# Multi-query attention, rotary grouped-query attention, then routed expert feed-forward, batch by batch

A Trainium2 kernel in raw Bass, and a series of changes to it. Each change is traced through the code, then its result is given.

The kernel runs eight batches of 256 rows through two attention phases, `step_a` and `step_b`, and then through eight routed experts in groups of 512 rows. Each engine has its own instruction stream. `pipeline` shifts the stages "P", "M", "S" and "T" against each other, so one step works on several batches at once. In the attention phases the banks of `ps_pm` and `ps_o` are handed around in rings of two: `pm_full` and `st_full` announce a filled bank, and `pm_free` and `st_free` announce a drained one. Weights and tables are loaded once and counted 16 per transfer on `w_in`, `wb_in` and `wc_in`, while `x` is loaded into `x_all` and counted on `x_in`. All ordering between engines and transfers comes from explicit semaphore waits.

## The inputs

The reference program's inputs, by name, type and shape:

~~~text
L0_attn_x: float32 [8, 256, 128]
L0_attn_Wq: float32 [128, 128]
L0_attn_bq: float32 [128]
L0_attn_Wk: float32 [128, 8]
L0_attn_bk: float32 [8]
L0_attn_Wv: float32 [128, 8]
L0_attn_bv: float32 [8]
L0_attn_Wo: float32 [128, 128]
L0_attn_bo: float32 [128]
L0_ffn_g1: float32 [128]
L0_ffn_g2: float32 [128]
L0_ffn_wq: float32 [128, 1024]
L0_ffn_wk: float32 [128, 256]
L0_ffn_wv: float32 [128, 256]
L0_ffn_wo: float32 [1024, 128]
L0_ffn_router_w: float32 [128, 8]
L0_ffn_router_b: float32 [8]
L0_ffn_w1: float32 [8, 128, 256]
L0_ffn_w2: float32 [8, 128, 256]
L0_ffn_w3: float32 [8, 256, 128]
~~~

## The kernel

This version passes the check below. Parts that the changes do not touch are left out, as marked.

~~~python
from contextlib import ExitStack
import numpy as np
import concourse.bass as bass
from concourse import mybir
F32 = mybir.dt.float32
F32R = mybir.dt.float32r
BF16 = mybir.dt.bfloat16
ALU = mybir.AluOpType
ACT = mybir.ActivationFunctionType
AX = mybir.AxisListType
P = 128
NB, T, C = 8, 256, 128
NT = T // P
NTILES = NB * NT
H = 16
DA = C // H
DB = 64
HKV = 4
G = H // HKV
E, HID = 8, 256
CAP = NB * T // E
EPS_LN, EPS_RMS = 1e-5, 1e-6
NEG = -1e30
NG = 512
QA = DA * (H + 1)
QB = (H + HKV) * DB
DIAG0, OFF, DIAG1 = 0, 1, 2
BLOCKS = {DIAG0: (0, 0), OFF: (0, 1), DIAG1: (1, 1)}
CHUNKS = [(DIAG0, 0), (DIAG0, 1), (OFF, 0), (DIAG1, 0), (OFF, 1), (DIAG1, 1)]
NCH = len(CHUNKS)
PM_A = [("P", "xT")] + [("M", f"m{i}") for i in range(6)] + [("P", "qkv")] \
    + [("M", f"m{i}") for i in range(6, 12)] + [("M", "nmT"), ("P", "qT"), ("P", "kT0"), ("P", "kT1")]
ST_A = [("S", "pv0"), ("T", "wo0"), ("T", "wo1"), ("S", "pv1")]
PM_B = [("M", f"m{i}") for i in range(4)] + [("P", "xT"), ("M", "m4"), ("M", "m5"), ("M", "m6"), ("M", "m7")] \
# ... lines 35 to 37 left out
ST_B = [("S", f"pv{i}") for i in range(6)] + [("T", "wo0"), ("T", "wo1"), ("S", "pv6"), ("S", "pv7"),
                                              ("T", "xfT"), ("T", "lg")]
AHEAD = {"P": 2, "M": 1, "S": 0, "T": -1}
FULL = 1
# ... lines 42 to 45 left out
    def active(self, step):
        return [use for stage, use in self.order if 0 <= step + AHEAD[stage] < NB]
# ... lines 48 to 51 left out
    def bank(self, step, use):
        return self.index(step, use)[0] % 2
    def full(self, step, use):
        fixed, more = self.index(step, use)
        return more * len(self.order) + (fixed + 1)
# ... lines 57 to 59 left out
    def total(self):
        return self.before + NB * len(self.order)
RING_PM_A, RING_ST_A = Ring(PM_A), Ring(ST_A)
RING_PM_B, RING_ST_B = Ring(PM_B, RING_PM_A.total()), Ring(ST_B, RING_ST_A.total())
def consts():
    pos = np.arange(T, dtype=np.float32).reshape(NT, P)
    def freq(d, n):
        return (np.float32(1.0) / np.float32(10000.0) ** (np.arange(0, d, 2, dtype=np.float32) / np.float32(d)))
# ... lines 68 to 78 left out
    iota = np.tile(np.arange(E, dtype=np.float32), (P, 1))
    f = np.concatenate([np.eye(P), rot, iota, E - iota, np.ones((P, P))], 1).astype(np.float32)
    add_row = np.eye(P)
    add_row[0] = 1.0
    by_query = np.where(p[None, :] > p[:, None], NEG, 0.0)
    by_key = by_query.T.copy()
    b = np.concatenate([np.eye(P), add_row, by_query, by_key, np.ones((P, P)), tri], 1)
    return f, b.astype(np.float32).astype(np.dtype("bfloat16"))
ROT = NT * DA * 2 + NT * DB * 2
CF_ID, CF_ROT, CF_IOTA, CF_DOWN, CF_ONES = 0, P, P + ROT, P + ROT + E, P + ROT + 2 * E
CF = CF_ONES + P
CB_ID, CB_ADD, CB_QMASK, CB_KMASK, CB_ONES, CB_TRI = (P * i for i in range(6))
CB = 6 * P
WB_IN = 16 * 8
CHAIN_A, CHAIN_B = 2 * NT + 4, 2 + 4
R96 = 3 * 4 * DA
HK = HID // P
GT = NG // P
NGROUPS = NB * T // NG
CHAIN_F = 2 * GT + 3 + 3 * 4
W_IN = 16 * (3 + 2 + 3 + 4 * DA + 1)
def build(nc, x, Wq, bq, Wk, bk, Wv, bv, Wo, bo, g1, g2, wq, wk, wv, wo, router_w, router_b,
          w1, w2, w3, cf, cb, out):
    with ExitStack() as ctx:
        inv_dram = nc.dram_tensor("inv_dram", (2 * H, P), F32, kind="Internal").ap()
        def sb(name, shape, dt=F32):
            return ctx.enter_context(nc.sbuf_tensor(name, shape, dt))
        def psum(name, shape):
            return ctx.enter_context(nc.psum_tensor(name, shape, F32))
        def sem(name):
            return ctx.enter_context(nc.semaphore(name))
# ... lines 110 to 210 left out
        down_full = sem("down_full")
        acc0_in, acc_in = sem("acc0_in"), sem("acc_in")
        chain_f, fin_in = sem("chain_f"), sem("fin_in")
        inv_sb = sem("inv_sb")
        oTa = oT[:, 0, 0, 0:2, :].rearrange("p g c -> p (g c)")
        def groups(eng, body):
            body(0)
            with eng.Fori(1, NGROUPS) as j:
                body(j)
        w_in = sem("w_in")
        wb_in = sem("wb_in")
        wc_in = sem("wc_in")
        x_in = sem("x_in")
        prep = sem("prep")
        zeroed = sem("zeroed")
        pm_full, st_full = sem("pm_full"), sem("st_full")
        pm_free = [sem("pm_free0"), sem("pm_free1")]
        st_free = [sem("st_free0"), sem("st_free1")]
        sc_full = sem("sc_full")
# ... lines 230 to 256 left out
        def tiles(ap, n):
            return ap[:, bass.ds(n * NT, NT), :]
        def emptied(eng, ring, step, use):
            free = pm_free if ring in (RING_PM_A, RING_PM_B) else st_free
            eng.wait_ge(free[ring.bank(step, use)], ring.freed(step, use) + 1)
        def some(value):
            return not isinstance(value, int) or value > 0
        def pipeline(eng, step):
            def one(s, u):
                step(s, u, {x for x, a in AHEAD.items() if not isinstance(s, int) or 0 <= s + a < NB})
            for s in range(-2, FULL):
                one(s, s % 2)
            with eng.Fori(0, (NB - 2 - FULL) // 2) as j:
                one(2 * j + FULL, FULL % 2)
                one(2 * j + (FULL + 1), 1 - FULL % 2)
            for s in range(FULL + 2 * ((NB - 2 - FULL) // 2), NB + 1):
                one(s, s % 2)
        block = ctx.enter_context(nc.Block())
        @block.sync
        def _(sp):
            nc.sync.dma_start(cft[:, :], cf).then_inc(w_in, 16)
            nc.sync.dma_start(wa_raw[:, 0:C], Wq).then_inc(w_in, 16)
            nc.sync.dma_start(wa_raw[:, C:C + DA], Wk).then_inc(w_in, 16)
            nc.sync.dma_start(wa_raw[:, C + DA:], Wv).then_inc(w_in, 16)
            nc.sync.dma_start(cbt[:, :], cb).then_inc(w_in, 16)
            for i, b in enumerate((bq, bk, bv)):
                lo = [0, C, C + DA][i]
                nc.sync.dma_start(ba_raw[:, lo:lo + b.shape[0]], b[None, :]).then_inc(w_in, 16)
            nc.sync.dma_start(boa[:, :], bo[None, :]).then_inc(w_in, 16)
            def row_of_max(ring, s):
                emptied(sp, ring, s, "nmT")
                for t in range(NT):
                    nc.sync.dma_start(nrow[0:1, :, P * t:P * (t + 1)],
                                      negmax[H * t:H * (t + 1), :]).then_inc(n_dma, 16)
            def step_a(s, u, on):
                if "M" in on:
                    row_of_max(RING_PM_A, s)
                if "S" in on:
                    emptied(sp, RING_ST_A, s, "pv1")
                    for t in range(NT):
                        for to, lo in ((ora, 0), (ords, 4 * DA)):
                            nc.sync.dma_start(to[:, P * t:P * (t + 1)], pvs[lo:lo + 4 * DA, t, :]) \
                                .then_inc(o_dma, 16)
                if "P" in on:
                    emptied(sp, RING_PM_A, s, "qT")
                    for i, part in enumerate((qh, qh, ql)):
                        nc.sync.dma_start(q96[u][4 * DA * i:4 * DA * (i + 1), :, :].bitcast(F32),
                                          part[:, :].bitcast(F32)).then_inc(q_dma, 16)
            for q in range(4):
                rows = 4 * DA
                for d in range(DA):
                    nc.sync.dma_start(woa[rows * q + 4 * d:rows * q + 4 * d + 4, :],
                                      Wo[rows * q + d:rows * (q + 1):DA, :]).then_inc(w_in, 16)
            pipeline(sp, step_a)
            def step_b(s, u, on):
                if "T" in on:
                    sp.wait_ge(inv_sb, s)
                    nc.sync.dma_start(inv_dram, sums[:, :]).then_inc(i_dma, 16)
                    sp.wait_ge(i_dma, 16 * s)
                    for b in range(2):
                        nc.sync.dma_start(oT[DB * b:DB * (b + 1)].rearrange("p t k g c -> p (t k g c)"),
                                          inv_dram[H * b:H * (b + 1), :].rearrange("(o h) c -> o (h c)", o=1)
                                          .broadcast_to([DB, H * P])) \
                            .then_inc(b_dma, 16)
                if "M" in on:
                    row_of_max(RING_PM_B, s)
                if "S" in on:
                    emptied(sp, RING_ST_B, s, "pv7")
                    for b in range(2):
                        lone = DB * (1 - b)
                        nc.sync.dma_start(sums[H * b:H * (b + 1), :],
                                          pvb[u][lone:lone + 1, b].rearrange("o t j c -> o (t j c)")) \
                            .then_inc(s_dma, 16)
            pipeline(sp, step_b)
            sp.wait_ge(oT_in, NB + NB - 1)
            nc.sync.dma_start(w1s, w1.rearrange("e c h -> c e h")).then_inc(wc_in, 16)
            nc.sync.dma_start(w2s, w2.rearrange("e c h -> c e h")).then_inc(wc_in, 16)
            sp.wait_ge(oT_in, NB + NB)
            nc.sync.dma_start(w3s, w3.rearrange("e (k p) c -> p e k c", p=P)).then_inc(wc_in, 16)
            def store(j):
                sp.wait_ge(fin_in, j + 1)
                nc.sync.dma_start(out.rearrange("b (t p) c -> p (b t) c", p=P)[:, bass.ds(j * GT, GT), :],
                                  yout[:, :, :]).then_inc(out_dma, 16)
            groups(sp, store)
            sp.wait_ge(out_dma, 16 * NGROUPS)
        @block.gpsimd
        def _(pool):
            for part in range(NB):
                nc.gpsimd.dma_start(x_all[:, NT * part:NT * (part + 1), :],
                                    x[part].rearrange("(t p) c -> p t c", p=P)).then_inc(x_in, 16)
            nc.gpsimd.memset(kz[:, :, :], 0.0).then_inc(zeroed, 1)
            for u in range(2):
                nc.gpsimd.memset(va[u][:, :, :, :, :], 0.0).then_inc(zeroed, 1)
            pool.wait_ge(zeroed, 3)
            for u in range(2):
                for q in range(4):
                    nc.gpsimd.memset(va[u][:, :, q, 1, DA * q:DA * (q + 1)], 1.0)
                nc.gpsimd.memset(vb[u][:, :, :, :], 1.0).then_inc(prep, 1)
            pool.wait_ge(w_in, W_IN)
            nc.gpsimd.tensor_copy(nrow[:, :, :].rearrange("p h (t c) -> p (h t) c", t=NT),
                                  kmask.unsqueeze(1).broadcast_to([P, H * NT, P])).then_inc(prep, 1)
            for i, (to, of) in enumerate(((wqkv[:, 0:H * DB], wq), (wqkv[:, H * DB:QB], wk), (wqkv[:, QB:], wv),
                                          (rw[:, :], router_w), (rb[:, :], router_b[None, :]),
                                          (g1b[:, :], g1[None, :].broadcast_to([P, C])),
                                          (g2b[:, :], g2[None, :].broadcast_to([P, C])),
                                          (wob[:, :, :], wo.rearrange("(j p) c -> p j c", p=P)))):
                nc.gpsimd.dma_start(to, of).then_inc(wb_in, 16)
            pool.wait_ge(x_in, 16 * NB)
            def step_a(s, u, on):
                if "P" in on:
                    n = s + 2
                    if some(n - 1):
                        pool.wait_ge(rot_in, n - 1)
                    nc.gpsimd.tensor_copy(xs[u][:, :, :], tiles(x_all, n)).then_inc(xs_in, 1)
            pipeline(pool, step_a)
            def step_b(s, u, on):
                n, m = s + 2, s - 1
                if "P" in on:
                    if some(n - 1):
                        pool.wait_ge(xn_in, n - 1)
                    nc.gpsimd.tensor_copy(xs[u][:, :, :], tiles(x1_all, n)).then_inc(xs_in, 1)
                if "T" in on:
                    pool.wait_ge(b_dma, 32 * s)
                    for b in range(2):
                        if "P" in on:
                            pool.wait_ge(xs_in, NB + n + 1)
                        else:
                            pool.wait_ge(v_in, NB)
                            pool.wait_ge(xfa_in, m)
                        for t in range(NT):
                            half = slice(DB * b, DB * (b + 1))
                            ins = nc.gpsimd.tensor_tensor(
                                oT[half, t], pvb[1 - u][half, b, t, :, :].rearrange("p k (g c) -> p k g c", g=G),
                                oT[half, t], ALU.mult)
                    ins.then_inc(oT_in, 1)
                    pool.wait_ge(oT_in, NB + s)
                def add_rotary(t):
                    for i in range(3):
                        emptied(pool, RING_PM_B, s, f"qkv{t}{i}")
                        w = 512 if i < 2 else HKV * DB
                        part = qkr[:, t, 512 * i:512 * i + w]
                        nc.gpsimd.tensor_tensor(part, part, prod[:, (3 * t + i) % 2, 0:w], ALU.add) \
                            .then_inc(add_in, 1)
                if "P" in on:
                    add_rotary(0)
                    add_rotary(1)
                if "P" in on:
                    pool.wait_ge(pm_full, RING_PM_B.full(s, "qkT00"))
                if "T" in on:
                    pool.wait_ge(xf_in, m + 1)
                    nc.gpsimd.tensor_copy(tiles(xf_all, m), xf[:, :, :])
                    emptied(pool, RING_ST_B, s, "xfT")
                    nc.gpsimd.tensor_copy(xfT_all[:, bass.ds(m * T, T)], xfT[:, :]).then_inc(xfa_in, 1)
                if "P" in on:
                    for b in range(2):
                        for t in range(NT):
                            v = qkr[:, t, QB:].rearrange("p (k b d) -> p k b d", b=2, d=DB)[:, :, b, :]
                            ins = nc.gpsimd.tensor_copy(vb[u][:, t, b::2, DB * b:DB * (b + 1)], v)
                    ins.then_inc(v_in, 1)
            pool.wait_ge(x1_in, NB)
            for u in range(2):
                nc.gpsimd.memset(kdiag[u][:, :, :, :].bitcast(F32), 0.0).then_inc(zeroed, 1)
            pipeline(pool, step_b)
        @block.tensor
        def _(pe):
            def pm(ring, s, use):
                b, f = ring.bank(s, use), ring.freed(s, use)
                if some(f):
                    pe.wait_ge(pm_free[b], f)
                return ps_pm[:, b, :]
            def st(ring, s, use):
                b, f = ring.bank(s, use), ring.freed(s, use)
                if some(f):
                    pe.wait_ge(st_free[b], f)
                return ps_o[:, b, :]
            def mask_rows(ring, s, i):
                o = pm(ring, s, f"m{i}")
                heads = 4 if i < 4 else 2
# ... lines 435 to 437 left out
                return o
            def max_rows(ring, s):
                o = pm(ring, s, "nmT")
                emptied(pe, ring, s, "m11")
                nc.tensor.transpose(o[0:NT * H, 0:P], rmax[:, :], ident).then_inc(pm_full, 1)
            def key_scores(count, c, products):
                kind, half = CHUNKS[c]
                kt, qt = BLOCKS[kind]
# ... lines 446 to 448 left out
                for b in range(2):
# ... lines 450 to 454 left out
                    if kind == OFF:
                        mm = nc.tensor.matmul(o, ones_b, row[0:1], start=False, stop=True)
                    else:
                        mm = nc.tensor.matmul(o, add_row, row, start=False, stop=True)
                mm.then_inc(sc_full, 1)
            def turn_x(ring, s, src):
                o = pm(ring, s, "xT")
                for t in range(NT):
                    mm = nc.tensor.transpose(o[:, P * t:P * (t + 1)], src[:, t, :], ident)
                mm.then_inc(pm_full, 1)
            pe.wait_ge(prep, 5)
            pe.wait_ge(w_in, W_IN)
            def step_a(s, u, on):
                n = s + 2
                def project_out():
                    if "T" in on:
                        for t in range(NT):
                            o = st(RING_ST_A, s, f"wo{t}")
                            if t == 0:
                                pe.wait_ge(oT_in, s)
                            nc.tensor.matmul(o[:, 0:C], oTa[:, P * t:P * (t + 1)], woa[:, :],
                                             start=True, stop=False)
                            nc.tensor.matmul(o[:, 0:C], ones_f[0:1], boa[:, :],
                                             start=False, stop=True).then_inc(st_full, 1)
                def scores(c):
                    if "S" in on:
                        key_scores(s, c, lambda hs, kt, qt: [(k96[u][:, hs.start // 4, P * kt:P * (kt + 1)],
                                                              q96[u][:, :, P * qt:P * (qt + 1)])])
                def values(qt):
                    if "S" in on:
                        o = st(RING_ST_A, s, f"pv{qt}")[0:8 * DA, :].rearrange("p (h t) -> p h t", h=4)
                        pe.wait_ge(probs, s * NCH + (2 if qt == 0 else NCH))
                        blocks = [(DIAG0, 0)] if qt == 0 else [(OFF, 0), (DIAG1, 1)]
                        for i, (kind, kt) in enumerate(blocks):
                            for q in range(4):
                                mm = nc.tensor.matmul(o, va[u][:, kt, q, :, :].rearrange("p k c -> p (k c)"),
                                                      pt[:, kind, 4 * q:4 * q + 4, :], start=i + q == 0,
                                                      stop=i == len(blocks) - 1 and q == 3)
                        mm.then_inc(st_full, 1)
                def project():
# ... lines 495 to 520 left out
                def maxima(lo, hi):
                    if "M" in on:
                        if lo == 0:
                            pe.wait_ge(q_dma, 48 * (s + 2))
                            if "P" not in on:
                                emptied(pe, RING_PM_A, s - 1, "kT1")
                        for i in range(lo, hi):
                            o = mask_rows(RING_PM_A, s, i)
                            q, k = (q96[1 - u][:, i, 0:P], k96[1 - u][:, :, 0:P]) if i < 4 else \
                                (q96[1 - u][:, (i - 4) // 2, P:], k96[1 - u][:, 2 * (i % 2):2 * (i % 2) + 2, :])
                            nc.tensor.matmul(o, q, k, start=False, stop=True, skip_group_check=True) \
                                .then_inc(pm_full, 1)
# ... lines 533 to 557 left out
            def step_b(s, u, on):
                n = s + 2
                def scores(c):
                    def products(hs, kt, qt):
                        hk = hs.start // G
                        half, pair = slice(DB * (hk % 2), DB * (hk % 2 + 1)), hk // 2
                        kk, qq = slice(P * kt, P * (kt + 1)), slice(P * qt, P * (qt + 1))
                        kh, kl = kdiag[u][half, pair, hk % 2, kk], klo[u][half, pair, kk]
                        qh, ql = qhi[u][half, pair::2, qq], qlo[u][half, pair::2, qq]
                        return [(kh, qh), (kl, qh), (kh, ql)]
                    if "S" in on:
                        key_scores(s + NB, c, products)
# ... lines 570 to 593 left out
                def project(t):
                    if "P" in on:
                        if t == 0:
                            emptied(pe, RING_PM_B, s, "xT")
                        for i in range(3):
                            o = pm(RING_PM_B, s, f"qkv{t}{i}")
                            nc.tensor.matmul(o, xT[u][:, P * t:P * (t + 1)], wqkv[:, 512 * i:512 * (i + 1)],
                                             start=True, stop=True).then_inc(pm_full, 1)
                def turn_qk(t):
                    for i in range(3) if "P" in on else ():
                        o = pm(RING_PM_B, s, f"qkT{t}{i}")
                        pe.wait_ge(add_in, 6 * n + (3 * t + i + 1))
                        for j in range(4 if i < 2 else 2):
                            mm = nc.tensor.transpose(o[:, P * j:P * (j + 1)],
                                                     qkr[:, t, 512 * i + P * j:512 * i + P * (j + 1)], ident)
                        mm.then_inc(pm_full, 1)
                def project_out():
                    for t in range(NT) if "T" in on else ():
                        o = st(RING_ST_B, s, f"wo{t}")
                        if t == 0:
                            pe.wait_ge(oT_in, NB + s)
                        for j in range(H // 2):
                            mm = nc.tensor.matmul(o[:, 0:C], oT[:, t, j % 2, j // 2, :], wob[:, j, :],
                                                  start=j == 0, stop=j == H // 2 - 1)
                        mm.then_inc(st_full, 1)
                if "S" in on:
                    pe.wait_ge(n_dma, 32 * (NB + s + 1))
                scores(0)
                maxima(0, 2)
                scores(1)
                maxima(2, 4)
                if "S" in on:
                    pe.wait_ge(v_in, s + 1)
                values(0, 2)
                if "P" in on:
                    pe.wait_ge(xn_in, n + 1)
                    turn_x(RING_PM_B, s, xn)
                scores(2)
                maxima(4, 6)
# ... lines 633 to 653 left out
                if "T" in on:
                    o = st(RING_ST_B, s, "lg")
                    emptied(pe, RING_ST_B, s, "xfT")
                    for t in range(NT):
                        nc.tensor.matmul(o[:, E * t:E * (t + 1)], xfT[:, P * t:P * (t + 1)], rw[:, :],
                                         start=True, stop=False)
                        mm = nc.tensor.matmul(o[:, E * t:E * (t + 1)], ones_f[0:1], rb[:, :],
                                              start=False, stop=True)
                    mm.then_inc(st_full, 1)
                turn_qk(1)
            pe.wait_ge(wb_in, WB_IN)
            pipeline(pe, step_b)
            def counts():
                pe.wait_ge(oh_in, 1)
                o = ps_o[:, 0, 0:2 * NTILES * E].rearrange("p (k t e) -> p k t e", k=2, t=NTILES)
                nc.tensor.matmul(o, tri, oh_b[:, :, :, :], start=True, stop=False, skip_group_check=True)
                for i in range(NTILES - 1):
                    mm = nc.tensor.matmul(o[:, :, i + 1:, :], cbt[:, CB_ONES:CB_ONES + P],
                                          oh_b[:, :, i, :].unsqueeze(2).broadcast_to([P, 2, NTILES - 1 - i, E]),
                                          start=False, stop=i == NTILES - 2, skip_group_check=True)
                mm.then_inc(cnt_in, 1)
            def group(j):
                xg = xfT_all[:, bass.ds(j * NG, NG)]
                def up(e):
                    for k in range(HK):
                        i = HK * e + k
                        need = j * (E * HK) + (i - 1)
                        if some(need):
                            pe.wait_ge(prod_e, need)
                        nc.tensor.matmul(ps_st[:, i % 2, 0, :], w1s[:, e, P * k:P * (k + 1)], xg, start=True, stop=True)
                        nc.tensor.matmul(ps_st[:, i % 2, 1, :], w2s[:, e, P * k:P * (k + 1)], xg,
                                         start=True, stop=True).then_inc(up_full, 1)
                def down(e):
                    pe.wait_ge(hid_in, j * (E * HK) + HK * (e + 1))
                    need = j * E + (e - 1)
                    if some(need):
                        pe.wait_ge(acc_in, need)
                    for t in range(GT):
                        for k in range(HK):
                            mm = nc.tensor.matmul(ps_pm[:, e % 2, C * t:C * (t + 1)], hid[:, e % 2, k, P * t:P * (t + 1)],
                                                  w3s[:, e, k, :], start=k == 0, stop=k == HK - 1)
                    mm.then_inc(down_full, 1)
                up(0)
                for e in range(E):
                    if e + 1 < E:
                        up(e + 1)
                    down(e)
# ... lines 701 to 705 left out
        def _(dve):
# ... lines 707 to 715 left out
            def mean_square(src, root, chain, at, var):
# ... lines 717 to 720 left out
                nc.vector.tensor_scalar(root.v[:, :], root.ss[:, :], 1.0 / C, EPS_RMS, ALU.mult, ALU.add) \
                    .then_inc(var, 1)
            dve.wait_ge(w_in, W_IN)
            for raw, to in ((wa_raw, wa), (ba_raw, ba)):
                nc.vector.tensor_copy(to[:, 0:C].rearrange("p (a d b) -> p a d b", a=4, d=DA),
                                      raw[:, 0:C].rearrange("p (a b d) -> p a d b", a=4, d=DA))
                nc.vector.tensor_copy(to[:, C:], raw[:, C:]).then_inc(prep, 1)
            dve.wait_ge(x_in, 16 * NB)
            def reduce_rows(ring, s, lo, hi, heads_of):
                for i in range(lo, hi):
                    b = ring.bank(s, f"m{i}")
                    dve.wait_ge(pm_full, ring.full(s, f"m{i}"))
                    nc.vector.tensor_reduce(heads_of(i), ps_pm[:, b, :].rearrange("p (h k) -> p h k", h=4 if i < 4 else 2),
                                            AX.X, ALU.max).then_inc(pm_free[b], 1)
            def step_a(s, u, on):
                n, m = s + 2, s - 1
                def heads(i):
                    r = rmax.rearrange("p (t a b) -> p t a b", t=NT, a=4)
                    return r[:, 0, :, i] if i < 4 else r[:, 1, 2 * (i % 2):2 * (i % 2) + 2, (i - 4) // 2]
                def maxima(lo, hi):
                    if "M" in on:
                        reduce_rows(RING_PM_A, s, lo, hi, heads)
                def rotate():
                    if "P" not in on:
                        return
                    b = RING_PM_A.bank(s, "qkv")
                    dve.wait_ge(pm_full, RING_PM_A.full(s, "qkv"))
                    src = ps_pm[:, b, 0:NT * (QA + DA)].rearrange("p (t k) -> p t k", t=NT)
                    m1, m2 = (prod[:, i, 0:NT * QA].rearrange("p (t k) -> p t k", t=NT) for i in range(2))
# ... lines 750 to 774 left out
                def split():
                    if "P" not in on:
                        return
                    b = RING_PM_A.bank(s, "qT")
                    dve.wait_ge(hi_in, n + 1)
                    for q in range(4):
# ... lines 781 to 787 left out
                    nc.vector.reciprocal(ords[:, :], ords[:, :]).then_inc(inv_in, 1)
                    dve.wait_ge(inv_in, s)
                    nc.vector.tensor_tensor(oTa, ora[:, :], ords[:, :], ALU.mult).then_inc(oT_in, 1)
                def residual():
                    if "T" not in on:
                        return
                    for t in range(NT):
                        b = RING_ST_A.bank(s, f"wo{t}")
                        dve.wait_ge(st_full, RING_ST_A.full(s, f"wo{t}"))
                        nc.vector.tensor_tensor(y[:, t, :], ps_o[:, b, 0:C], tiles(x_all, m)[:, t, :],
                                                ALU.add).then_inc(st_free[b], 1)
                    for t in range(NT):
                        emptied(dve, RING_ST_A, s, f"wo{t}")
                        nc.vector.bn_stats(stat[:, t, :], y[:, t, :]).then_inc(chain_t, 1)
                    dve.wait_ge(chain_t, CHAIN_A * m + NT)
                    nc.vector.memset(carrier[:, :], 0.0)
                    for t in range(NT):
                        nc.vector.bn_aggr(mv[:, t, :], stat[:, t, :]).then_inc(chain_t, 1)
                    dve.wait_ge(chain_t, CHAIN_A * m + 2 * NT)
                    nc.vector.tensor_scalar(root_t.v[:, :], mv[:, :, 1], EPS_LN, None, ALU.add).then_inc(var_t, 1)
                def layernorm():
                    if "T" not in on:
# ... lines 810 to 826 left out
            def step_b(s, u, on):
# ... lines 828 to 831 left out
                def maxima(lo, hi):
                    if "M" in on:
                        reduce_rows(RING_PM_B, s, lo, hi, heads)
                def rotate(t):
                    for i in range(3) if "P" in on else ():
                        b = RING_PM_B.bank(s, f"qkv{t}{i}")
                        dve.wait_ge(pm_full, RING_PM_B.full(s, f"qkv{t}{i}"))
                        at = 6 * n + (3 * t + i)
                        if some(at - 1):
# ... lines 841 to 843 left out
                        def heads(ap, lo, hi):
                            return ap.rearrange("p (h d) -> p h d", h=nh)[:, :, lo:hi]
                        def tab(k, lo, hi):
                            return rot_b[:, k, t, lo:hi].unsqueeze(1).broadcast_to([P, nh, hi - lo])
# ... lines 848 to 888 left out
                if "T" in on:
                    for t in range(NT):
                        b = RING_ST_B.bank(s, f"wo{t}")
                        dve.wait_ge(st_full, RING_ST_B.full(s, f"wo{t}"))
                        nc.vector.tensor_tensor(y[:, t, :], ps_o[:, b, 0:C], tiles(x1_all, m)[:, t, :],
                                                ALU.add).then_inc(st_free[b], 1)
# ... lines 895 to 915 left out
                split(1)
            dve.wait_ge(wb_in, WB_IN)
            pipeline(dve, step_b)
            def route():
                at = [0]
                def link(ins):
                    at[0] += 1
                    ins.then_inc(chain_r, 1)
                    dve.wait_ge(chain_r, at[0])
                def per_expert(ap):
                    return ap.unsqueeze(2).broadcast_to([P, NTILES, E])
                def per_tile(ap):
                    return ap.unsqueeze(1).broadcast_to([P, NTILES, E])
                TT, V = nc.vector.tensor_tensor, nc.vector
# ... lines 930 to 944 left out
                dve.wait_ge(e_in, 1)
                link(V.tensor_scalar(ru[:, 3], ru[:, 2], 1.0, None, ALU.add))
                link(V.reciprocal(score[:, 0], ru[:, 3]))
                link(TT(score[:, 1], ru[:, 2], score[:, 0], ALU.mult))
# ... lines 949 to 958 left out
                link(TT(fits[:, :], fits[:, :], score[:, :], ALU.mult))
                link(TT(score[:, :], score[:, :], fits[:, :], ALU.subtract))
                link(TT(wx[:, :], score[:, 0], score[:, 1], ALU.add))
                link(TT(ru[:, 1], fits[:, 0], fits[:, 1], ALU.add))
                link(TT(rt[:, 0], per_tile(iota), per_expert(ru[:, 0]), ALU.is_equal))
                link(TT(we[:, :, :], rt[:, 0], per_expert(ru[:, 1]), ALU.mult))
            def group(j):
                gt = bass.ds(j * GT, GT)
                if some(j):
                    dve.wait_ge(fin_in, j)
                for t in range(GT):
                    nc.vector.scalar_tensor_tensor(acc[:, t, :], xf_all[:, gt, :][:, t, :], wx[:, gt][:, t:t + 1],
                                                   z_all[:, gt, :][:, t, :], ALU.mult, ALU.add).then_inc(acc0_in, 1)
# ... lines 972 to 995 left out
                def link(ins, n=1):
                    k[0] += n
                    ins.then_inc(chain_f, 1)
                    if n == 1:
                        dve.wait_ge(chain_f, c0 + k[0])
                V, TT = nc.vector, nc.vector.tensor_tensor
# ... lines 1002 to 1025 left out
                ins.then_inc(fin_in, 1)
            route()
            dve.wait_ge(xfa_in, NB)
            groups(dve, group)
        @block.scalar
        def _(act):
            nc.scalar.preload_act_table_set("natural_log_exp_and_others")
            def exp_chunk(count, c, scale):
                kind, half = CHUNKS[c]
                act.wait_ge(sc_full, count * NCH + (c + 1))
                nc.scalar.activation(pt[:, kind, 8 * half:8 * half + 8, :],
                                     ps_st[:, c % 2, :, :].rearrange("p b (h t) -> p (b h) t", h=4),
                                     ACT.Exp, scale=scale).then_inc(probs, 1)
            def neg_max(ring, s, count):
                b = ring.bank(s, "nmT")
                act.wait_ge(pm_full, ring.full(s, "nmT"))
                if some(count):
                    act.wait_ge(n_dma, 32 * count)
                nc.scalar.activation(negmax[:, :], ps_pm[0:NT * H, b, 0:P], ACT.Copy, scale=-1.0) \
                    .then_inc(pm_free[b], 1)
            def turned_x(ring, s, u):
                b = ring.bank(s, "xT")
                act.wait_ge(pm_full, ring.full(s, "xT"))
                nc.scalar.activation(xT[u][:, :], ps_pm[:, b, 0:T], ACT.Copy).then_inc(pm_free[b], 1)
            def inverse_root(root, var, ln, r0, count):
                act.wait_ge(var, count)
                nc.scalar.activation(root.ln[:, :], root.v[:, :], ACT.Ln).then_inc(ln, 1)
                act.wait_ge(ln, count)
                nc.scalar.activation(root.r0[:, :], root.ln[:, :], ACT.Exp, scale=-0.5).then_inc(r0, 1)
            def step_a(s, u, on):
                n, m = s + 2, s - 1
                def high_parts():
                    if "P" in on:
                        b = RING_PM_A.bank(s, "qT")
                        act.wait_ge(pm_full, RING_PM_A.full(s, "qT"))
                        if some(n):
                            act.wait_ge(q_dma, 48 * n)
                        nc.scalar.activation(qh[:, :], ps_pm[:, b, 0:T], ACT.Copy).then_inc(hi_in, 1)
                        for i in range(2):
                            b = RING_PM_A.bank(s, f"kT{i}")
                            act.wait_ge(pm_full, RING_PM_A.full(s, f"kT{i}"))
                            nc.scalar.activation(k96[u][:, 2 * i:2 * i + 2, :],
                                                 ps_pm[0:R96, b, :].rearrange("p (a t) -> p a t", a=2),
                                                 ACT.Copy).then_inc(pm_free[b], 1)
                def take_values(qt):
                    if "S" in on:
                        b = RING_ST_A.bank(s, f"pv{qt}")
                        act.wait_ge(st_full, RING_ST_A.full(s, f"pv{qt}"))
                        if qt == 0 and "T" in on:
                            act.wait_ge(o_dma, 64 * s)
                        nc.scalar.activation(pvs[:, qt, :], ps_o[0:8 * DA, b, :], ACT.Copy).then_inc(st_free[b], 1)
                def exp(c):
                    if "S" in on:
                        exp_chunk(s, c, DA ** -0.5)
                if "P" in on:
                    turned_x(RING_PM_A, s, u)
                exp(0)
                exp(1)
                take_values(0)
                exp(2)
                exp(3)
                exp(4)
                if "T" in on:
                    inverse_root(root_t, var_t, ln_t, r0_t, m + 1)
                exp(5)
                if "M" in on:
                    neg_max(RING_PM_A, s, s + 1)
                take_values(1)
                high_parts()
            pipeline(act, step_a)
            def step_b(s, u, on):
                n, m = s + 2, s - 1
                def exp(c):
                    if "S" in on:
                        exp_chunk(s + NB, c, DB ** -0.5)
                def take_values(lo, hi):
                    for i in range(lo, hi) if "S" in on else ():
                        b = RING_ST_B.bank(s, f"pv{i}")
                        act.wait_ge(st_full, RING_ST_B.full(s, f"pv{i}"))
                        if i == 0 and some(s - 1):
                            act.wait_ge(oT_in, NB + s - 1)
                        qt, hk = i // HKV, i % HKV
                        nc.scalar.activation(pvb[u][:, hk % 2, qt, hk // 2, :], ps_o[:, b, :], ACT.Copy) \
                            .then_inc(st_free[b], 1)
                def high_parts(t):
                    for i in range(3) if "P" in on else ():
                        b = RING_PM_B.bank(s, f"qkT{t}{i}")
                        act.wait_ge(pm_full, RING_PM_B.full(s, f"qkT{t}{i}"))
                        src = ps_pm[:, b, :].rearrange("p (j t) -> p j t", j=4)
                        cols = slice(P * t, P * (t + 1))
                        if i < 2:
                            ins = nc.scalar.activation(qhi[u][:, 4 * i:4 * i + 4, cols], src, ACT.Copy)
                        else:
                            for k in range(2):
                                half = slice(DB * k, DB * (k + 1))
                                ins = nc.scalar.activation(kdiag[u][half, :, k, cols], src[half, 0:2], ACT.Copy)
                        ins.then_inc(hi_in, 1)
                exp(0)
                if "P" in on:
                    inverse_root(root_p, var_p, ln_p, r0_p, n + 1)
                exp(1)
                take_values(0, 2)
                if "P" in on:
                    turned_x(RING_PM_B, s, u)
                exp(2)
                take_values(2, 4)
                exp(3)
                take_values(4, 6)
                exp(4)
                if "T" in on:
                    inverse_root(root_t, var_t, ln_t, r0_t, NB + m + 1)
                exp(5)
                if "M" in on:
                    neg_max(RING_PM_B, s, NB + s + 1)
                take_values(6, 8)
                if "T" in on:
                    b = RING_ST_B.bank(s, "xfT")
                    act.wait_ge(st_full, RING_ST_B.full(s, "xfT"))
                    if some(m):
                        act.wait_ge(xfa_in, m)
                    nc.scalar.activation(xfT[:, :], ps_o[:, b, 0:T], ACT.Copy).then_inc(st_free[b], 1)
                high_parts(0)
                high_parts(1)
            act.wait_ge(zeroed, 5)
            pipeline(act, step_b)
            def group(j):
                def copy(i):
                    act.wait_ge(up_full, j * (E * HK) + (i + 1))
                    need = j * (E * HK) + (i - 1)
                    if some(need):
                        act.wait_ge(prod_e, need)
                    nc.scalar.activation(asb[:, i % 2, :], ps_st[:, i % 2, 0, :], ACT.Copy).then_inc(a_in, 1)
                def gelu(i):
                    act.wait_ge(prod_e, j * (E * HK) + (i + 1))
                    need = j * E + (i // HK - 1)
                    if i % HK == 0 and some(need):
                        act.wait_ge(down_full, need)
                    nc.scalar.activation(hid[:, i // HK % 2, i % HK, :], gated[:, i % 2, :], ACT.Gelu).then_inc(hid_in, 1)
                copy(0)
                for i in range(E * HK):
                    if i + 1 < E * HK:
                        copy(i + 1)
                    gelu(i)
# ... lines 1169 to 1172 left out
_NAMES = ["L0_attn_x", "L0_attn_Wq", "L0_attn_bq", "L0_attn_Wk", "L0_attn_bk", "L0_attn_Wv", "L0_attn_bv",
          "L0_attn_Wo", "L0_attn_bo", "L0_ffn_g1", "L0_ffn_g2", "L0_ffn_wq", "L0_ffn_wk", "L0_ffn_wv",
          "L0_ffn_wo", "L0_ffn_router_w", "L0_ffn_router_b", "L0_ffn_w1", "L0_ffn_w2", "L0_ffn_w3"]
def kernel(**inputs):
# ... lines 1177 to 1181 left out
    for name, a in [(n, inputs[n]) for n in _NAMES] + [("table_f32", cf), ("table_bf16", cb)]:
        a = np.ascontiguousarray(a)
        arrays[f"in_{name}"] = a
        args.append(nc.dram_tensor(f"in_{name}", a.shape, mybir.dt.from_np(a.dtype), kind="ExternalInput").ap())
    args.append(nc.dram_tensor("out_0", (NB, T, C), F32, kind="ExternalOutput").ap())
# ... lines 1187 to 1190 left out
~~~

## The check

Each version is built for the chip and then run in the instruction-level simulator with its race detector on. The run must end, and the outputs must be finite and agree with the reference within bounds. A version can fail by a data race (a PSUM bank conflict among them), a semaphore race, a deadlock, NaN or inf, wrong values, a read of memory that it has not written, or a refusal by the build. The simulator fills memory that was never written with NaN and refuses most reads of bytes that still belong to an earlier tile.

## Change 1, to the kernel above

~~~diff
--- before.py
+++ after.py
@@ -725,7 +725,6 @@
                 nc.vector.tensor_copy(to[:, 0:C].rearrange("p (a d b) -> p a d b", a=4, d=DA),
                                       raw[:, 0:C].rearrange("p (a b d) -> p a d b", a=4, d=DA))
                 nc.vector.tensor_copy(to[:, C:], raw[:, C:]).then_inc(prep, 1)
-            dve.wait_ge(x_in, 16 * NB)
             def reduce_rows(ring, s, lo, hi, heads_of):
                 for i in range(lo, hi):
                     b = ring.bank(s, f"m{i}")
~~~

The change removes the vector engine's wait for `x_in` to reach `16 * NB`, which stood ahead of its attention pipeline. Two things are to be checked: whether the reads of `x_all` in `residual` remain ordered after all eight loads through the `x_in` wait in `pool` and the semaphores up to `st_full`, and whether every vector instruction ahead of `residual` depends on no part of `x_all` still being loaded.

The pool queue issues eight loads into `x_all`, each adding 16 to `x_in`, and stops at `pool.wait_ge(x_in, 16 * NB)` ahead of its pipeline. Eight times 16 is 128, so that wait passes only with every load landed. The first copy into `xs`, which raises `xs_in`, comes after it and brings `x` into the attention. The kernel above is clean under the race detector, so batch 0's transposes in `turn_x`, in step -2, follow that copy. `residual` first runs in step 1, because "T" is -1 in `AHEAD`. Its reads stand behind `st_full` from the `wo` matmuls, later on the same tensor queue. The Trainium skill's page "PSUM — Partial Sum Buffer" states that matmuls complete in program order, so all eight loads precede the reads.

Ahead of `residual`, the printed vector instructions read `wa_raw` and `ba_raw` behind `w_in`, PSUM banks behind `pm_full`, and `ora` with `ords`. None has `x_all` as an operand. Both vector increments of `prep` already stood before the removed line, so the tensor engine's start is unchanged.

Verdict: it passes the check.

Result: the version passed the check.

## Change 2, on top of change 1

~~~diff
--- before.py
+++ after.py
@@ -220,7 +220,8 @@
         w_in = sem("w_in")
         wb_in = sem("wb_in")
         wc_in = sem("wc_in")
-        x_in = sem("x_in")
+        wo_in = sem("wo_in")
+        x0_in, x_in = sem("x0_in"), sem("x_in")
         prep = sem("prep")
         zeroed = sem("zeroed")
         pm_full, st_full = sem("pm_full"), sem("st_full")
@@ -304,9 +305,9 @@
                                           part[:, :].bitcast(F32)).then_inc(q_dma, 16)
             for q in range(4):
                 rows = 4 * DA
-                for d in range(DA):
-                    nc.sync.dma_start(woa[rows * q + 4 * d:rows * q + 4 * d + 4, :],
-                                      Wo[rows * q + d:rows * (q + 1):DA, :]).then_inc(w_in, 16)
+                nc.sync.dma_start(woa[rows * q:rows * (q + 1), :],
+                                  Wo[rows * q:rows * (q + 1), :].rearrange("(h d) c -> d h c", d=DA)) \
+                    .then_inc(wo_in, 16)
             pipeline(sp, step_a)
             def step_b(s, u, on):
                 if "T" in on:
@@ -472,6 +473,7 @@
                             o = st(RING_ST_A, s, f"wo{t}")
                             if t == 0:
                                 pe.wait_ge(oT_in, s)
+                            pe.wait_ge(wo_in, 64)
                             nc.tensor.matmul(o[:, 0:C], oTa[:, P * t:P * (t + 1)], woa[:, :],
                                              start=True, stop=False)
                             nc.tensor.matmul(o[:, 0:C], ones_f[0:1], boa[:, :],
~~~

The change loads `woa` with four rearranged transfers counted on a new semaphore `wo_in`, adds a wait for it in `project_out`, and declares `x0_in`. Two things are to be checked: whether the transfers still counted on `w_in` add up to the `W_IN` that the engines wait for, and whether each rearranged transfer puts the rows of `Wo` into `woa` in the order `oTa` expects.

The transfers that still end in `.then_inc(w_in, 16)` are `cft`, three into `wa_raw`, `cbt`, three into `ba_raw`, and `boa`. Nine times 16 is 144. `W_IN = 16 * (3 + 2 + 3 + 4 * DA + 1)` has `DA` equal to 8, so it is 16 times 41, or 656. The missing 512 is the 32 `woa` loads, now four transfers counted on `wo_in`.

Every `w_in` transfer stands ahead of the sync queue's pipeline, so the count ends at 144. `pool.wait_ge(w_in, W_IN)` and `dve.wait_ge(w_in, W_IN)` both stop there. `prep` holds 2 from the `vb` memsets; the `nrow` copy and the two vector increments lie behind those waits. The tensor engine stays at `pe.wait_ge(prep, 5)`, the scalar engine waits in `turned_x` for `pm_full`, and the sync queue waits in step -2 for `qT` to be emptied.

In the rearranged transfer, row 8h + d of a 32-row block goes to row 4d + h, as the loop over `d` placed it, and four times 16 meets `wo_in` at 64. That place holds, but the tensor engine never reaches its wait on `wo_in`.

Verdict: it deadlocks.

Result: the version deadlocked.

~~~text
DeadlockException: Deadlock detected!
simulate(): machine quiescent with 24 timeline(s) still parked — deadlock:
  core 0 I-317: parked on SemWait { wait: SyncWait { sync_type: semaphore, id: 114, ant_name: Some("w_in"), wait_mode: sem_ge_imm, wait_value: Some(656), wait_reg: None }, receive_overhead_ns: 35 }
  core 0 I-318: parked on DeviceAcquire { device: Engine { engine: Pool, component: WAIT_STAGE }, role: OTHER, parts: DeviceParts { mask: 65535, mode: 0 } }
  core 0 I-3251: parked on SemWait { wait: SyncWait { sync_type: semaphore, id: 114, ant_name: Some("w_in"), wait_mode: sem_ge_imm, wait_value: Some(656), wait_reg: None }, receive_overhead_ns: 7 }
  core 0 I-3252: parked on DeviceAcquire { device: Engine { engine: DVE, component: WAIT_STAGE }, role: OTHER, parts: DeviceParts { mask: 65535, mode: 0 } }
[cut]
~~~

## Change 3, on top of change 1

~~~diff
--- before.py
+++ after.py
@@ -96,7 +96,7 @@
 GT = NG // P
 NGROUPS = NB * T // NG
 CHAIN_F = 2 * GT + 3 + 3 * 4
-W_IN = 16 * (3 + 2 + 3 + 4 * DA + 1)
+W_IN = 16 * 9
 def build(nc, x, Wq, bq, Wk, bk, Wv, bv, Wo, bo, g1, g2, wq, wk, wv, wo, router_w, router_b,
           w1, w2, w3, cf, cb, out):
     with ExitStack() as ctx:
@@ -220,7 +220,8 @@
         w_in = sem("w_in")
         wb_in = sem("wb_in")
         wc_in = sem("wc_in")
-        x_in = sem("x_in")
+        wo_in = sem("wo_in")
+        x0_in, x_in = sem("x0_in"), sem("x_in")
         prep = sem("prep")
         zeroed = sem("zeroed")
         pm_full, st_full = sem("pm_full"), sem("st_full")
@@ -341,9 +342,6 @@
             sp.wait_ge(out_dma, 16 * NGROUPS)
         @block.gpsimd
         def _(pool):
-            for part in range(NB):
-                nc.gpsimd.dma_start(x_all[:, NT * part:NT * (part + 1), :],
-                                    x[part].rearrange("(t p) c -> p t c", p=P)).then_inc(x_in, 16)
             nc.gpsimd.memset(kz[:, :, :], 0.0).then_inc(zeroed, 1)
             for u in range(2):
                 nc.gpsimd.memset(va[u][:, :, :, :, :], 0.0).then_inc(zeroed, 1)
@@ -367,6 +365,7 @@
                     n = s + 2
                     if some(n - 1):
                         pool.wait_ge(rot_in, n - 1)
+                    pool.wait_ge(*(x0_in, 16) if isinstance(n, int) and n == 0 else (x_in, 16))
                     nc.gpsimd.tensor_copy(xs[u][:, :, :], tiles(x_all, n)).then_inc(xs_in, 1)
             pipeline(pool, step_a)
             def step_b(s, u, on):
@@ -472,6 +471,7 @@
                             o = st(RING_ST_A, s, f"wo{t}")
                             if t == 0:
                                 pe.wait_ge(oT_in, s)
+                            pe.wait_ge(wo_in, 64)
                             nc.tensor.matmul(o[:, 0:C], oTa[:, P * t:P * (t + 1)], woa[:, :],
                                              start=True, stop=False)
                             nc.tensor.matmul(o[:, 0:C], ones_f[0:1], boa[:, :],
~~~

The change sets `W_IN` to `16 * 9`, removes the pool queue's loads of `x_all`, and adds waits on `x0_in`, `x_in` and `wo_in`. Two things are to be checked: whether transfers in this version fill `x_all` and raise `x0_in` and `x_in` to every awaited value, and whether the `woa` loads raise `wo_in` to 64 while `w_in` at `W_IN` covers all the buffers it guards.

The removed loop raised `x_in` eight times by 16, and `pool.wait_ge(x_in, 16 * NB)` still asks for 128. `x0_in` and `wo_in` are created by this diff, whose lines only wait for them. These waits would park the pool queue and the tensor engine. The pool queue meets `pool.wait_ge(w_in, W_IN)` earlier, though, and a stall shows only once the whole machine has stopped, so `w_in` is met first.

On `w_in` the sync queue still counts 41 transfers: nine into `cft`, `wa_raw`, `cbt`, `ba_raw` and `boa`, then 32 into `woa`, with no wait between them. They total 656, while `dve.wait_ge(w_in, W_IN)` now asks for 144.

The Trainium skill's page "DMA: Bandwidth & Descriptors" states that completion is not FIFO per issuing engine, and that a transfer on k engines issued from the sync queue has 16 - k added at once. A four-row `woa` load has k = 4, so twelve of them add 144 before their data lands. Different transfers can satisfy the wait, and the vector copies can read `wa_raw` before `Wq` arrives, on a chip too.

Verdict: it fails with a semaphore race.

Result: the version failed with a semaphore race.

~~~text
SemaphoreRace: DVE (I-3277) waits for semaphore $114 w_in >= 144, which can be met by SP (I-52) (incremented it to 16), SP (I-53) (incremented it to 32), SP (I-54) (incremented it to 48), SP (I-55) (incremented it to 64), SP (I-56) (incremented it to 80), SP (I-57) (incremented it to 96), SP (I-58) (incremented it to 112), SP (I-59) (incremented it to 128), SP (I-60) (incremented it to 144) and also by SP (I-57) (incremented it to 96), SP (I-58) (incremented it to 112), SP (I-59) (incremented it to 128), SP (I-60) (incremented it to 144), SP (I-61) (incremented it to 160), SP (I-62) (incremented it to 176), SP (I-63) (incremented it to 192), SP (I-64) (incremented it to 208), SP (I-65) (incremented it to 224): on hardware the wait may pass after either.
~~~

## Change 4, to the kernel above

~~~diff
--- before.py
+++ after.py
@@ -96,7 +96,7 @@
 GT = NG // P
 NGROUPS = NB * T // NG
 CHAIN_F = 2 * GT + 3 + 3 * 4
-W_IN = 16 * (3 + 2 + 3 + 4 * DA + 1)
+W_IN = 16 * 9
 def build(nc, x, Wq, bq, Wk, bk, Wv, bv, Wo, bo, g1, g2, wq, wk, wv, wo, router_w, router_b,
           w1, w2, w3, cf, cb, out):
     with ExitStack() as ctx:
@@ -220,7 +220,8 @@
         w_in = sem("w_in")
         wb_in = sem("wb_in")
         wc_in = sem("wc_in")
-        x_in = sem("x_in")
+        wo_in = sem("wo_in")
+        x0_in, x_in = sem("x0_in"), sem("x_in")
         prep = sem("prep")
         zeroed = sem("zeroed")
         pm_full, st_full = sem("pm_full"), sem("st_full")
@@ -304,9 +305,9 @@
                                           part[:, :].bitcast(F32)).then_inc(q_dma, 16)
             for q in range(4):
                 rows = 4 * DA
-                for d in range(DA):
-                    nc.sync.dma_start(woa[rows * q + 4 * d:rows * q + 4 * d + 4, :],
-                                      Wo[rows * q + d:rows * (q + 1):DA, :]).then_inc(w_in, 16)
+                nc.sync.dma_start(woa[rows * q:rows * (q + 1), :],
+                                  Wo[rows * q:rows * (q + 1), :].rearrange("(h d) c -> d h c", d=DA)) \
+                    .then_inc(wo_in, 16)
             pipeline(sp, step_a)
             def step_b(s, u, on):
                 if "T" in on:
@@ -341,9 +342,6 @@
             sp.wait_ge(out_dma, 16 * NGROUPS)
         @block.gpsimd
         def _(pool):
-            for part in range(NB):
-                nc.gpsimd.dma_start(x_all[:, NT * part:NT * (part + 1), :],
-                                    x[part].rearrange("(t p) c -> p t c", p=P)).then_inc(x_in, 16)
             nc.gpsimd.memset(kz[:, :, :], 0.0).then_inc(zeroed, 1)
             for u in range(2):
                 nc.gpsimd.memset(va[u][:, :, :, :, :], 0.0).then_inc(zeroed, 1)
@@ -355,18 +353,12 @@
             pool.wait_ge(w_in, W_IN)
             nc.gpsimd.tensor_copy(nrow[:, :, :].rearrange("p h (t c) -> p (h t) c", t=NT),
                                   kmask.unsqueeze(1).broadcast_to([P, H * NT, P])).then_inc(prep, 1)
-            for i, (to, of) in enumerate(((wqkv[:, 0:H * DB], wq), (wqkv[:, H * DB:QB], wk), (wqkv[:, QB:], wv),
-                                          (rw[:, :], router_w), (rb[:, :], router_b[None, :]),
-                                          (g1b[:, :], g1[None, :].broadcast_to([P, C])),
-                                          (g2b[:, :], g2[None, :].broadcast_to([P, C])),
-                                          (wob[:, :, :], wo.rearrange("(j p) c -> p j c", p=P)))):
-                nc.gpsimd.dma_start(to, of).then_inc(wb_in, 16)
-            pool.wait_ge(x_in, 16 * NB)
             def step_a(s, u, on):
                 if "P" in on:
                     n = s + 2
                     if some(n - 1):
                         pool.wait_ge(rot_in, n - 1)
+                    pool.wait_ge(*(x0_in, 16) if isinstance(n, int) and n == 0 else (x_in, 16))
                     nc.gpsimd.tensor_copy(xs[u][:, :, :], tiles(x_all, n)).then_inc(xs_in, 1)
             pipeline(pool, step_a)
             def step_b(s, u, on):
@@ -472,6 +464,7 @@
                             o = st(RING_ST_A, s, f"wo{t}")
                             if t == 0:
                                 pe.wait_ge(oT_in, s)
+                            pe.wait_ge(wo_in, 64)
                             nc.tensor.matmul(o[:, 0:C], oTa[:, P * t:P * (t + 1)], woa[:, :],
                                              start=True, stop=False)
                             nc.tensor.matmul(o[:, 0:C], ones_f[0:1], boa[:, :],
@@ -791,6 +784,8 @@
                 def residual():
                     if "T" not in on:
                         return
+                    dve.wait_ge(x0_in, 16)
+                    dve.wait_ge(x_in, 16)
                     for t in range(NT):
                         b = RING_ST_A.bank(s, f"wo{t}")
                         dve.wait_ge(st_full, RING_ST_A.full(s, f"wo{t}"))
@@ -1029,6 +1024,14 @@
             groups(dve, group)
         @block.scalar
         def _(act):
+            nc.scalar.dma_start(x_all[:, 0:NT, :], x[0].rearrange("(t p) c -> p t c", p=P)).then_inc(x0_in, 16)
+            nc.scalar.dma_start(x_all[:, NT:, :], x[1:].rearrange("b (t p) c -> p (b t) c", p=P)).then_inc(x_in, 16)
+            for to, of in ((wqkv[:, 0:H * DB], wq), (wqkv[:, H * DB:QB], wk), (wqkv[:, QB:], wv),
+                           (rw[:, :], router_w), (rb[:, :], router_b[None, :]),
+                           (g1b[:, :], g1[None, :].broadcast_to([P, C])),
+                           (g2b[:, :], g2[None, :].broadcast_to([P, C])),
+                           (wob[:, :, :], wo.rearrange("(j p) c -> p j c", p=P))):
+                nc.scalar.dma_start(to, of).then_inc(wb_in, 16)
             nc.scalar.preload_act_table_set("natural_log_exp_and_others")
             def exp_chunk(count, c, scale):
                 kind, half = CHUNKS[c]
~~~

The change moves the `x_all` and `wb_in` loads to the scalar queue, splits `x_all` between `x0_in` and `x_in`, and loads `woa` in four transfers counted on `wo_in`. Two things are to be checked: whether every wait on `x_in`, in `dve` as in `pool`, asks for a value its loads reach, and whether the rearranged transfers give `woa` the row order `oTa` expects.

The eight pool loads that took `x_in` to 128 are gone. In their place the scalar queue issues one transfer for `x[0]`, adding 16 to `x0_in`, and one for `x[1:]`, adding 16 to `x_in`. The waits in `pool` and the two new ones in `residual` ask for 16, which these loads reach. The diff leaves `dve.wait_ge(x_in, 16 * NB)` ahead of the vector pipeline, and it asks for 128. With its one transfer complete, `x_in` rests at 16, short by 112.

The two `prep` increments precede that line, so the tensor engine gets past `pe.wait_ge(prep, 5)` and starts. The vector engine never reaches `rotate`, nor the multiply into `oTa` that raises `oT_in`, nor the `fin_in` increments. `pe.wait_ge(oT_in, s)` in step 1 and `sp.wait_ge(fin_in, j + 1)` depend on those increments, so the run cannot end.

In the `woa` transfers, row 8h + d of each 32-row block lands at row 4d + h, the placement of the old loop, and four times 16 gives the awaited 64. That place holds; the vector engine stops on `x_in`.

Verdict: it deadlocks.

Result: the version deadlocked.

~~~text
DeadlockException: Deadlock detected!
simulate(): machine quiescent with 14 timeline(s) still parked — deadlock:
  The program has branches, so an instruction said to be still to come may never run.
  Core 0: DVE is stuck at I-3245 (EventSemaphore, just before kernel.py:749): x_in (Sem119) is 16 and must be >= 128. Everything found on this core that adds to it has run; ACT I-5312 (DMACopy, kernel.py:1028) is the last in program order.
  Core 0: ACT is stuck at I-5325 (Activation, kernel.py:1066): pm_full (Sem122) is 2 and must be >= 3. PE I-674 (Matmult, kernel.py:503) would add 1, but comes 1 instruction after I-673, where PE is stuck; 261 more instructions would add to it.
  Core 0: PL is stuck at I-315 (EventSem
~~~
